# A change to a kernel

A Trainium2 kernel in raw Bass. Each change is traced through the code before it is run; then its result is given, and at the end why.

## The inputs

From the reference program:

~~~python
kernel_name = 'mk_gnn_preln_d4_gnn_r8_1a58f6'
~~~

The reference program's inputs, by name, type and shape:

~~~text
x: float32 [1250, 512]
src: int32 [40000]
dst: int32 [40000]
edge_attr_20: float32 [40000, 20]
edge_attr_4: float32 [40000, 4]
edge_type_32: int32 [40000]
edge_weight: float32 [40000]
edge_weight1: float32 [40000, 1]
L0_gnn_bases: float32 [8, 512, 512]
L0_gnn_w_comp: float32 [32, 8]
L0_gnn_h_bias: float32 [512]
L1_gnn_W1: float32 [512, 512]
L1_gnn_b1: float32 [512]
L1_gnn_W2: float32 [512, 512]
L1_gnn_b2: float32 [512]
L2_gnn_w_in2f_s: float32 [128, 32]
L2_gnn_w_in2f_v: float32 [128, 32]
L2_gnn_W1: float32 [20, 32]
L2_gnn_b1: float32 [32]
L2_gnn_W2: float32 [32, 192]
L2_gnn_b2: float32 [192]
L2_gnn_w_f2o1_s: float32 [64, 128]
L2_gnn_w_f2o1_v: float32 [64, 128]
L2_gnn_w_f2o2_s: float32 [128, 128]
L2_gnn_w_f2o2_v: float32 [128, 128]
L3_gnn_label: int32 [1]
L3_gnn_W1_l: float32 [512, 512]
L3_gnn_W1_r: float32 [512, 512]
L3_gnn_b1: float32 [512]
L3_gnn_W2_l: float32 [512, 512]
L3_gnn_W2_r: float32 [512, 512]
L3_gnn_b2: float32 [512]
~~~

## The kernel

This version passes the check below. Parts that the changes do not touch are left out, as marked.

~~~python
import concourse.bass as bass
from concourse import mybir
from contextlib import ExitStack
P = 128
NODES, FEAT, EDGES = 1250, 512, 40000
BLOCKS = -(-NODES // P)
LAST = NODES - (BLOCKS - 1) * P
HALF = BLOCKS // 2
KIN = FEAT // P
CHUNKS = 320
REAL_CHUNKS = -(-EDGES // P)
TAIL = EDGES - (REAL_CHUNKS - 1) * P
BASES, RELS = 8, 32
WIN = 16
WINDOWS = -(-NODES // WIN)
DSTP = WINDOWS * WIN
AWIN = WIN * BLOCKS
FULL_QUADS = REAL_CHUNKS // 4
REST = REAL_CHUNKS - 4 * FULL_QUADS
RING = 8
QUAD = 4
LAPS = REAL_CHUNKS // (4 * RING)
STEPS = 81
PLACES = STEPS * QUAD
RADIALS = -(-STEPS // QUAD)
SLOTS = RADIALS * QUAD * QUAD * P
ROW = 32
ZROW = 128
FILLS = 6
YCOL, RCUT, DSTC, SRCC = 20, 24, 25, 26
RAD, HID = 20, 32
MSG = 256
PADDST = 4096
LOG2 = 0.6931471805599453
IS3 = 3.0 ** -0.5
EPS = 1e-5
NEAR = 31
RING_H = 4
UPPER_FIRST = [9, 5, 6, 7, 8, 0, 1, 2, 3, 4]
ADJ_ORDER = [9, 0, 5, 1, 6, 2, 7, 3, 8, 4]
ETS = 8
SLICES = CHUNKS // QUAD // ETS
NEAR_CHUNKS, SELF = 94, 8
PACK = 1 << 16
OFFSET = 1 << 24
assert EDGES // P + BLOCKS <= PLACES
assert (EDGES - (SELF * BLOCKS - 1) * P) // P + BLOCKS <= STEPS * (QUAD - 1) and SELF * BLOCKS <= STEPS
def rows(n):
    return P if n < BLOCKS - 1 else LAST
class Count:
    def __init__(self):
        self.n = 0
    def up(self):
        self.n = self.n + 1
        return 1
def graph_layers(nc, src, dst, dst_next, etype, norm, attr, x, bases, w_comp, h_bias, g_w1, g_b1, g_w2, g_b2,
# ... lines 57 to 61 left out
    ALU, ACT = mybir.AluOpType, mybir.ActivationFunctionType
    h_rows = nc.dram_tensor("h_rows", (NODES, FEAT), f32).ap()
    x1_rows = nc.dram_tensor("x1_rows", (HALF * P, FEAT), f32).ap()
    slots = nc.dram_tensor("slots", (SLOTS, ROW), f32).ap()
    u_rows = nc.dram_tensor("u_rows", (NODES, P), f32).ap()
    ctx = ExitStack()
    with ctx:
        def sb(scope, name, shape, dt):
            return scope.enter_context(nc.sbuf_tensor(name, shape, dt))
        def sem(name):
            return ctx.enter_context(nc.semaphore(name))
        ident = sb(ctx, "ident", [P, P], f32)
        ones = sb(ctx, "ones", [P, P], f32)
        below = sb(ctx, "below", [P, P], bf16)
        ones_b = sb(ctx, "ones_b", [P, P], bf16)
# ... lines 77 to 147 left out
        SORTED = 6 * CHUNKS
# ... lines 149 to 155 left out
        late = ExitStack()
# ... lines 157 to 171 left out
        u_near = sb(late, "u_near", [P, 2, P], f32r)
        py = sb(late, "py", [P, 2, QUAD, 2 * HID], f32)
        vy = sb(late, "vy", [P, QUAD, 3, HID], f32)
        v_sum = sb(late, "v_sum", [P, QUAD, HID], f32)
        sw = sb(late, "sw", [P, QUAD, HID], f32)
        yr = sb(late, "yr", [P, 2, QUAD * QUAD, 4], f32)
        msg = sb(late, "msg", [P, 2, QUAD, MSG], f32)
        hot = sb(late, "hot", [P, 2, QUAD, P], f32)
        soft = sb(late, "soft", [P, 2, QUAD * P], f32)
        hid = sb(late, "hid", [P, 2, QUAD * P], f32)
        wa = sb(late, "wa", [P, KIN, FEAT], f32)
        seg_i = sb(late, "seg_i", [1, PLACES], i32)
        wb = sb(late, "wb", [P, KIN, FEAT], f32)
        b_a = sb(late, "b_a", [P, FEAT], f32)
        b_b = sb(late, "b_b", [P, FEAT], f32)
        ws_t = sb(late, "ws_t", [P, HID], f32)
        wv_t = sb(late, "wv_t", [P, HID], f32)
        at = sb(late, "at", [P, 2, QUAD, QUAD, ROW], f32)
        agg = sb(late, "agg", [P, BLOCKS * MSG], f32)
        flat = sb(late, "flat", [P, 14 * P], f32)
        low = sb(late, "low", [P, 2, FEAT], f32)
        src_of = sb(late, "src_of", [P, 2, QUAD * QUAD, 1], i32)
        at_t = sb(late, "at_t", [P, QUAD * P], f32)
        iota_h = sb(late, "iota_h", [P, P], f32)
        w1_blk = sb(late, "w1_blk", [P, P], f32)
        w2_blk = sb(late, "w2_blk", [P, QUAD * P], f32)
        b1_c = sb(late, "b1_c", [P, 1], f32)
        b2_f = sb(late, "b2_f", [3, 2, P], f32)
        b2_r = sb(late, "b2_r", [3, P], bf16)
        b2_p = sb(late, "b2_p", [3, 3, P], bf16)
        ident_b = sb(late, "ident_b", [P, P], bf16)
        dst_b = sb(late, "dst_b", [P, QUAD, 1], bf16)
        row_neg = sb(late, "row_neg", [P, 1], f32)
        seg_k = sb(late, "seg_k", [1, BLOCKS], f32)
        late.close()
        seg_f, seg_g = (t[0:1, 0:PLACES] for t in (at_t, flat))
        os_t, ov_t, qs_t, qv_t = (flat[:, P * i:P * (i + 1)] for i in range(4))
        agg_t = flat[:, 4 * P:8 * P].rearrange("p (a j n) -> p a j n", a=2, j=2)
        ssp = flat[:, 8 * P:14 * P].rearrange("p (a j n) -> p a j n", a=2, j=3)
        sv_t = at[:, :, :, :, :].rearrange("p a s c w -> p a s (c w)")
        u_out = agg[:, BLOCKS * P:2 * BLOCKS * P].rearrange("p (n f) -> p n f", f=P)
        w1_t = [xt[:, 0, :], xt[:, 1, :], z[:, 3, 4, 0:FEAT], z[:, 3, 5, 0:FEAT]]
        ps_all = ctx.enter_context(nc.psum_tensor("ps", [P, 8, 512], f32))
        ps = [ps_all[:, i, :] for i in range(8)]
        acc = ps_all[:, 3:8, :].rearrange("p i n -> p (i n)")
        def semaphores(names):
            return [sem(n) for n in names.split()]
# ... lines 219 to 243 left out
        h_row, tr_pe, ht_ok, lin_pe, hi_ok, agg_pe, pr_pe, out_ok = semaphores(
            "h_row tr_pe ht_ok lin_pe hi_ok agg_pe pr_pe out_ok")
        u_pe, u_ev, t_pe, t_act, h_pe, h_act, h_ok, w_pe, y_ok, p_ok, v_ok, m_ok, m_pe, agg_ok, pre_ok = semaphores(
            "u_pe u_ev t_pe t_act h_pe h_act h_ok w_pe y_ok p_ok v_ok m_ok m_pe agg_ok pre_ok")
        q_t, q_ev, q_o, q_act, q_ok, q_pe, q_x = semaphores("q_t q_ev q_o q_act q_ok q_pe q_x")
        dve_o, act_o = semaphores("dve_o act_o")
        at_free, near_pe, near_ev = semaphores("at_free near_pe near_ev")
        ld_w1, ld_mu, ld_w3, ld_w4, ld_w5, ld_next, split_ok = semaphores("ld_w1 ld_mu ld_w3 ld_w4 ld_w5 ld_next split_ok")
        RANK_PACE, RANK_BEHIND = HALF - 1, 1
        COUNTS, FIRST_COUNT = HALF + 2, BLOCKS
        TURN = (5, 4)
        OCT = 2 * QUAD
        OCTS = REAL_CHUNKS // OCT
        LOW_OCT, LOW_STEP = ((BASES + 2) * KIN + 3 - FIRST_COUNT) * COUNTS // OCT, 2
        LAST_ORDER = [HALF - 1, 0, 1, 2, 3]
        assert REAL_CHUNKS == OCTS * OCT + 1 and LOW_OCT + HALF * LOW_STEP < OCTS
        assert FIRST_COUNT + -(-REAL_CHUNKS // COUNTS) <= (2 * BASES - 1) * KIN
        REAL_QUADS = -(-REAL_CHUNKS // QUAD)
        ATT_DONE = [16 * len([t for t in range(REAL_CHUNKS) if t // QUAD % 2 == par]) for par in range(2)]
        def steps(eng, n, first, last, body, skip=0):
            for i in range(skip, first):
                body(i)
            with eng.Fori(first, n - last) as i:
                body(i)
            for i in range(n - last, n):
                body(i)
        def valid(st):
            return not isinstance(st, int) or 0 <= st < STEPS
        FIRST_BODY = (-QUAD, -1, 0, QUAD)
        def message_steps(eng, body, first=-QUAD):
            for st in range(first, 8):
                body(st, st // QUAD, st % 2, st % 8)
            with eng.Fori(1, STEPS // 8) as i:
                for s8 in range(8):
                    body(i * 8 + s8, i * 2 + s8 // QUAD, s8 % 2, s8)
            for st in range(STEPS // 8 * 8, STEPS):
                body(st, st // QUAD, st % 2, st % 8)
        def more(r):
            return not isinstance(r, int) or r < RADIALS
        def loaded(r, rpar):
            return (r - rpar) * 8 + 16
        def lap16(st, s):
            return 2 * (st - s) + 16 * (s // 8) + 16
        def lap_u(st, s, columns):
            return 2 * columns * (st - s) + 16 * columns
        def in_reg(eng, value):
            return value if isinstance(value, int) else eng.to_reg(value)
        def after(eng, s, value):
            if not isinstance(value, int) or value > 0:
                eng.wait_ge(s, value)
        block = ctx.enter_context(nc.Block())
        @block.sync
        def _(sp):
# ... lines 297 to 319 left out
            def attributes(g, par, lap):
                after(sp, st_att[par], 16 * QUAD * lap)
                sp.dma_start(att[:, par, :, :], attr[:, bass.ds(g * QUAD, QUAD), :]).then_inc(ld_att[par], 16)
            def attribute_pair(i):
                for par in range(2):
                    attributes(2 * i + par, par, i)
# ... lines 326 to 331 left out
            for c in range(QUAD):
                h = slice(HID * c, HID * (c + 1))
                sp.dma_start(w1_blk[HID * c:HID * c + RAD, h], m_w1).then_inc(ld_mp, 16)
                sp.dma_start(w2_blk[h, P * c:P * (c + 1)], m_w2).then_inc(ld_mp, 16)
                sp.dma_start(b1_c[h, :], m_b1).then_inc(ld_mp, 16)
            sp.dma_start(b2_f[:, 0, :], m_b2.to_broadcast([3, P])).then_inc(ld_mp, 16)
            def sorted_quad(qn, par):
                if not isinstance(qn, int) or qn >= 2:
                    sp.wait_ge(at_free, qn - 1)
                    sp.wait_ge(t_pe, qn - 1)
                    sp.wait_ge(y_ok, qn - 1)
                sp.dma_start(at[:, par, :, :, :].rearrange("p s c w -> p (s c w)"),
                             slots[bass.ds(qn * QUAD * QUAD * P, QUAD * QUAD * P), :].rearrange(
                                 "(p t) w -> p (t w)", p=P)).then_inc(ld_at[par], 16)
            for qn in range(2):
                sorted_quad(qn, qn)
            sp.wait_ge(u_ev, BLOCKS)
            sp.dma_start(os_t[0:2 * HID, :], m_os).then_inc(ld_mq, 16)
            for i in range(2):
                sp.dma_start(ov_t[2 * HID * i:2 * HID * (i + 1), :], m_ov).then_inc(ld_mq, 16)
            sp.dma_start(qs_t, m_qs).then_inc(ld_mq, 16)
            sp.dma_start(qv_t, m_qv).then_inc(ld_mq, 16)
# ... lines 354 to 358 left out
            def sorted_pair(i):
                for par in range(2):
                    sorted_quad(2 * i + par, par)
# ... lines 362 to 373 left out
        def _(act):
            def normed_rows(k, i, n, src_t, to):
                r = rows(n)
                act.wait_ge(ln_rs, BLOCKS * k + i + 1)
                return nc.scalar.activation(to, src_t[0:r, n, :], ACT.Relu, bias=nmr[0:r, n:n + 1], scale=rstd[0:r, n:n + 1])
            def std_of(k, i, n):
                r = rows(n)
                act.wait_ge(ln_stat, BLOCKS * k + i + 1)
                nc.scalar.activation(std[0:r, n:n + 1], mv[0:r, n, 1:2], ACT.Sqrt, bias=epsb[0:r, :]).then_inc(ln_std, 1)
            def row_slot(q, n):
                after(act, tr_pe, q - RING_H + 1)
                return hr[0:rows(n), q % RING_H, :]
            def evacuate_transposed(q, n):
                r = rows(n)
                act.wait_ge(tr_pe, q + 1)
                nc.scalar.activation(ht[:, :, n * P:n * P + r],
                                     ps[TURN[q % 2]][:, :].rearrange("p (k c) -> p k c", k=KIN)[:, :, 0:r], ACT.Copy)\
                    .then_inc(ht_ok, 1)
            def upper_part(p, n, scale=1.0):
                r = rows(n)
                act.wait_ge(lin_pe, p + 1)
                nc.scalar.activation(hs[0:r, n, :], ps[6 + p % 2][0:r, :], ACT.Copy, scale=scale).then_inc(hi_ok, 1)
            act.wait_ge(const, 1)
            def clear(to, n):
                nc.scalar.activation(to, epsb[:, :].to_broadcast([P, n]), ACT.Copy, scale=0.0).then_inc(z_zero_a, 1)
# ... lines 399 to 414 left out
            def base_tile(use, k):
                if use:
                    act.wait_ge(tile_pe, (use - 1) * KIN + k + 1)
                act.dma_start(base_t[:, k, :], bases[use % BASES, k * P:(k + 1) * P, :]).then_inc(ld_base[k], 16)
# ... lines 419 to 512 left out
            def radial(st, r, par, s8):
# ... lines 514 to 516 left out
                    act.wait_ge(act_o, 3 * (r + 1) + 3)
                    nc.scalar.activation(hot_u[:, :], at_t[:, :], ACT.Relu, bias=1.0, scale=-1.0).then_inc(near_ev, 1)
                if more(r + 1) and s8 % QUAD == 3:
                    half = (s8 // QUAD + 1) % 2 * QUAD
                    act.wait_ge(near_pe, 2 * (r + 1) + 2)
                    after(act, m_ok, st - 3)
                    nc.scalar.activation(u[:, half:half + QUAD, 0, :], ps[2].rearrange("p (s f) -> p s f", f=P), ACT.Copy)\
                        .then_inc(near_ev, 1)
                if valid(st + 1):
                    rn, rpar = (r + (s8 + 1) // QUAD - s8 // QUAD, (s8 + 1) // QUAD % 2)
                    act.wait_ge(w_pe, st + 2)
                    act.wait_ge(y_ok, rn + 1)
                    after(act, m_ok, st)
                    for c in range(QUAD):
                        q = (s8 + 1) % QUAD * QUAD + c
                        last = nc.scalar.activation(py[:, 1 - par, c, :], ps[1 - par][:, c * P:c * P + 2 * HID],
                                                    ACT.Copy, scale=yr[:, rpar, q, 0:1])
                    last.then_inc(p_ok, 1)
                if more(r + 1) and s8 % QUAD == 0:
                    act.wait_ge(t_pe, r + 2)
                    after(act, h_pe, r + 1)
                    nc.scalar.activation(at_t[:, :], ps[2][:, :], ACT.Copy).then_inc(t_act, 1)
                if more(r + 1) and s8 % QUAD == 1:
                    act.wait_ge(h_pe, r + 2)
                    after(act, h_ok, r + 1)
                    nc.scalar.activation(soft[:, 1, :], ps[2][:, :], ACT.Relu, bias=b1_c[:, :])
                    nc.scalar.activation(soft[:, 0, :], ps[2][:, :], ACT.Abs, bias=b1_c[:, :]).then_inc(act_o, 1)
                    act.wait_ge(act_o, 3 * (r + 1) + 1)
                    nc.scalar.activation(soft[:, 0, :], soft[:, 0, :], ACT.Exp, scale=-1.0).then_inc(act_o, 1)
                    act.wait_ge(act_o, 3 * (r + 1) + 2)
                    nc.scalar.activation(soft[:, 0, :], soft[:, 0, :], ACT.Ln, bias=1.0).then_inc(h_act, 1)
# ... lines 548 to 553 left out
            act.wait_ge(ld_mq, 16 * 5)
            scale_f = (2 * HID) ** -0.5
            n_o = Count()
            n_o.n = 3 * RADIALS
# ... lines 558 to 607 left out
        def _(pool):
# ... lines 609 to 617 left out
            nc.gpsimd.memset(ones[:, :], 1.0)
            nc.gpsimd.memset(ones_b[:, :], 1.0)
            nc.gpsimd.memset(epsb[:, :], EPS)
            nc.gpsimd.memset(slot_i[:, :], 0)
# ... lines 622 to 629 left out
            def copy_indices(at_chunk, par):
                nc.gpsimd.tensor_copy(idx[:, par, :], src_i[:, bass.ds(at_chunk, 2 * RING)]).then_inc(idx_ok, 1)
# ... lines 632 to 647 left out
            def rest_of_program(skip):
# ... lines 649 to 679 left out
                nc.gpsimd.memset(w1_blk[:, :], 0.0)
                nc.gpsimd.memset(w2_blk[:, :], 0.0).then_inc(cnt_zero, 1)
                pool.wait_ge(st_u, 16 * BLOCKS)
                def gather_dst(st, par, s8):
# ... lines 684 to 730 left out
        def _(pe):
            mm = nc.tensor.matmul
            pe.wait_ge(const, 2)
            pe.wait_ge(win_out, 1)
            mm(ps[5][:, 0:CHUNKS], ones[0:1, :], win_f, start=True, stop=True).then_inc(win_pe, 1)
            pe.wait_ge(cnt_in, 1)
            mm(ps[6][0:1, 0:1], inside[:, 0:1], ones[:, 0:1], start=True, stop=True).then_inc(cnt_pe, 1)
            def spread_types(i):
                j, half = i // 2, i % 2
                mm(ps[3 + half][:, :], et_sel[:, j, :, :].rearrange("p q r -> p (q r)"), et_b[:, half * 4 * P:(half + 1) * 4 * P],
                   start=True, stop=True).then_inc(et_pe, 1)
# ... lines 742 to 746 left out
            for i in range(2 * SLICES):
                j, half = i // 2, i % 2
                if i == BLOCKS:
                    pe.wait_ge(cnt_in, 3)
                    mm(ps[6][0:1, 1:BLOCKS + 2], ones[:, 0:1], near_n[:, :], start=True, stop=True).then_inc(cnt_pe, 1)
                pe.wait_ge(et_hot, i + 1)
                if i >= 6:
# ... lines 754 to 764 left out
            def add_edges(bank, h_slot, s_of):
                for k in range(KIN):
                    last = mm(bank[:, k * P:(k + 1) * P], gath[:, h_slot, k * P:(k + 1) * P],
                              s_of.rearrange("p b d -> p (b d)"), start=True, stop=True)
                return last
            def edge_ring(i, first, chunks=RING):
                for slot in range(chunks):
                    if slot % QUAD == 0:
                        pe.wait_ge(spread_ok, i * 2 + slot // QUAD + 1)
                    pe.wait_ge(gathered[slot], i * 16 + 16)
                    if not first:
                        pe.wait_ge(z_add, i * RING + slot - RING + 2)
                    add_edges(ps[slot], slot, spread[:, slot // QUAD, slot % QUAD, :, :]).then_inc(z_pe, 1)
            with pe.If(fit == 1):
                edge_ring(0, True)
                with pe.Fori(1, REAL_CHUNKS // RING) as i:
                    edge_ring(i, False)
                edge_ring(REAL_CHUNKS // RING, False, REST)
            with pe.Else():
                with pe.Fori(0, REAL_CHUNKS) as c:
# ... lines 785 to 788 left out
            def layers(upper, lower, graph, near):
                def transpose_rows(q, n, vectors=False):
                    r = rows(n)
                    pe.wait_ge(h_row, q + 1)
                    after(pe, ht_ok, q - 1)
                    bank, h = ps[TURN[q % 2]], hr[0:r, q % RING_H, :]
                    for k in range(KIN):
                        part = h[:, k - 1 + P:FEAT:3] if vectors and k else h[:, k * P:(k + 1) * P]
                        last = nc.tensor.transpose(bank[:, k * P:k * P + r], part, ident[0:r, 0:r])
                    last.then_inc(tr_pe, 1)
                def product(p, q, n, w):
                    r = rows(n)
                    pe.wait_ge(ht_ok, q + 1)
                    after(pe, split_ok, p - 1)
                    for k in range(KIN):
                        last = mm(ps[6 + p % 2][0:r, :], ht[:, k, n * P:n * P + r], w[k], start=(k == 0), stop=(k == KIN - 1))
                    last.then_inc(lin_pe, 1)
                def aggregate(lap, n, bank, order=range(BLOCKS)):
                    r = rows(n)
                    for i, s in enumerate(order):
                        if n == 0:
                            if lap == 0:
                                pe.wait_ge(adj_ok, i + 1)
                            pe.wait_ge(split_ok, lap * BLOCKS + (UPPER_FIRST.index(s) if lap == 0 else i) + 1)
                        for part in (upper, lower):
                            last = mm(bank[0:r, :], graph[0:rows(s), s, n * P:n * P + r], part[0:rows(s), s, :],
                                      start=(i == 0 and part is upper), stop=(i == BLOCKS - 1 and part is lower))
                    last.then_inc(agg_pe, 1)
                def weight(t):
                    return [t[:, k, :] for k in range(KIN)]
# ... lines 819 to 840 left out
                def u_product(n):
                    r = rows(n)
                    pe.wait_ge(ht_ok, 2 * BLOCKS + n + 1)
                    if n == 0:
                        pe.wait_ge(split_ok, 2 * BLOCKS)
                    after(pe, u_ev, n - 1)
                    for j in range(4):
                        last = mm(ps[6 + n % 2][0:r, j * HID:(j + 1) * HID], ht[:, j, n * P:n * P + r],
                                  (ws_t if j == 0 else wv_t)[:, :], start=True, stop=True)
                    last.then_inc(u_pe, 1)
# ... lines 851 to 860 left out
                def load_places(ap):
                    return nc.values_load_multi_w_load_instructions(
                        ap, engines=[mybir.EngineType.PE], min_val=0, max_val=MSG * (BLOCKS - 1),
                        skip_runtime_bounds_check_because="counted on the chip")[1]
                def message(st, r, par, s8):
                    if more(r + 1) and s8 % QUAD == 2:
                        pe.wait_ge(y_ok, r + 2)
                        pe.wait_ge(act_o, 3 * (r + 1) + 1)
                        for q in range(QUAD):
                            last = mm(ps[2][:, q * P:(q + 1) * P], dst_b[:, q, :].broadcast_to([P, P]), ident_b[:, :],
                                      start=True, stop=True)
                        last.then_inc(near_pe, 1)
                    if more(r + 1) and s8 % QUAD == 3:
                        pe.wait_ge(near_ev, 2 * (r + 1) + 1)
                        for q in range(QUAD):
                            for part in range(2):
                                last = mm(ps[2][:, q * P:(q + 1) * P], hot_u[:, q * P:(q + 1) * P], u_near[:, part, :],
                                          start=(part == 0), stop=(part == 1))
                        last.then_inc(near_pe, 1)
                    if valid(st + 1):
                        rn, rpar = (r + (s8 + 1) // QUAD - s8 // QUAD, (s8 + 1) // QUAD % 2)
                        pe.wait_ge(h_ok, rn + 1)
                        after(pe, m_ok, st)
                        q = (s8 + 1) % QUAD
                        mm(ps[1 - par][:, :], ones_b[0:3, :], b2_r[:, :].unsqueeze(1).broadcast_to([3, QUAD, P]),
                           start=True, stop=False)
                        mm(ps[1 - par][:, :], hid[:, rpar, q * P:(q + 1) * P], w2_blk[:, :], start=False, stop=True)\
                            .then_inc(w_pe, 1)
                    if more(r + 1) and s8 % QUAD == 0:
                        rpar = (s8 // QUAD + 1) % 2
                        pe.wait_ge(ld_at[rpar], loaded(r + 1, rpar))
                        after(pe, t_act, r + 1)
                        after(pe, h_act, r + 1)
                        after(pe, near_ev, 2 * (r + 1))
                        for q in range(QUAD):
                            last = nc.tensor.transpose(ps[2][:, q * P:(q + 1) * P],
                                                       at[:, rpar, q, :, :].rearrange("p c w -> p (c w)"), ident[:, :])
                        last.then_inc(t_pe, 1)
                    if more(r + 1) and s8 % QUAD == 1:
                        pe.wait_ge(t_act, r + 2)
                        after(pe, h_act, r + 1)
                        mm(ps[2][:, :], w1_blk[:, :], at_t[:, :], start=True, stop=True).then_inc(h_pe, 1)
                    if valid(st):
                        if near:
# ... lines 905 to 909 left out
                        for c in range(QUAD):
                            last = mm(acc[:, bass.ds(place[c], MSG)], hot[:, par, c, :], msg[:, par, c, :], start=False, stop=False)
                        last.then_inc(m_pe, 1)
                pe.wait_ge(out_ok, 2 * BLOCKS)
# ... lines 914 to 917 left out
                for i in range(3, 8):
                    mm(ps[i], ones_b[0:1, :], agg[0:1, 0:256].bitcast(bf16), start=True, stop=False)
                message_steps(pe, message, 1 - QUAD)
                for i in range(3, 8):
                    last = mm(ps[i], ones_b[0:1, :], agg[0:1, 0:256].bitcast(bf16), start=False, stop=True)
                last.then_inc(m_pe, 1)
                pe.wait_ge(ld_mq, 16 * 5)
                pe.wait_ge(agg_ok, HALF)
                pe.wait_ge(q_x, 1)
                for n in range(-2, BLOCKS + 3):
                    if n + 2 < BLOCKS:
# ... lines 929 to 931 left out
                        for j in range(2):
                            last = nc.tensor.transpose(ps[0][:, j * P:j * P + r],
                                                       agg[0:r, m * MSG + j * P:m * MSG + (j + 1) * P], ident[0:r, 0:r])
                        last.then_inc(q_t, 1)
                    if 0 <= n + 1 < BLOCKS:
# ... lines 937 to 939 left out
                        after(pe, q_act, m)
                        mm(ps[1][:, 0:r], os_t[0:2 * HID, :], agg_t[0:2 * HID, m % 2, 0, 0:r], start=True, stop=True)
                        for c in (1, 0, 2):
                            h = slice(2 * HID * (1 - c % 2), 2 * HID * (2 - c % 2))
                            last = mm(ps[1 if c % 2 else 2][:, (c + 1) * P:(c + 1) * P + r], ov_t[h, :],
                                      agg_t[h, m % 2, (c + 1) // 2, 0:r], start=True, stop=True)
                        last.then_inc(q_o, 1)
                    if 0 <= n < BLOCKS:
                        r = rows(n)
                        pe.wait_ge(q_ok, n + 1)
                        after(pe, q_x, n + 1)
                        mm(ps[3][0:r, 0:P], sv_t[:, n % 2, 0, 0:r], qs_t, start=True, stop=True)
                        for c in range(3):
                            last = mm(ps[3][0:r, (c + 1) * P:(c + 2) * P], sv_t[:, n % 2, c + 1, 0:r], qv_t,
                                      start=True, stop=True)
                        last.then_inc(q_pe, 1)
# ... lines 956 to 961 left out
                for lap in (2, 3):
# ... lines 963 to 972 left out
                    for n in range(BLOCKS):
# ... lines 974 to 976 left out
                        for k in range(KIN):
                            last = mm(ps[2 + n % 2][0:r, :], ht[:, k, n * P:n * P + r], wb[:, k, :],
                                      start=(k == 0), stop=(k == KIN - 1))
                        last.then_inc(pr_pe, 1)
                        if lap == 2 and n:
                            transpose_rows(4 * BLOCKS + n - 1, n - 1)
            def rank(k):
                if k == 0:
                    mm(ps[7][:, 0:1], ones[0:1, :], fit_f[:, :], start=True, stop=True)
                pe.wait_ge(in_ok, k + 1)
                mm(ps[5][:, 0:CHUNKS], below[:, :], in_blk, start=True, stop=True)
                mm(ps[6][:, 0:CHUNKS], ones_b[:, :], in_blk, start=True, stop=True).then_inc(rank_pe, 1)
            def count(t):
                pe.wait_ge(hot_ok, t + 1)
                if t >= 2:
                    pe.wait_ge(a_add, t)
                mm(ps[5 + t % 2][:, 0:AWIN], hot_s[:, t % QUAD, :], hot_d[:, t % QUAD, :], start=True, stop=True)\
                    .then_inc(a_pe, 1)
            def degrees():
                pe.wait_ge(cnt_done, 1)
                for n in range(BLOCKS):
                    r = rows(n)
                    part_of, a = deg_part[n // HALF], n % HALF * P
                    last = mm(ps[7][0:r, n:n + 1], part_of[:, a:a + r], ones[:, 0:1], start=True, stop=True)
                last.then_inc(deg_pe, 1)
            def base_products(between):
                pe.wait_ge(edges_done, 1)
                between(-1)
                def product_of(half, b, k, j):
                    n = half * HALF + j
                    return mm(ps[j][0:rows(n), :], z[:, k, b, n * P:n * P + rows(n)], base_t[:, k, :],
                              start=(b == 0 and k == 0), stop=(b == BASES - 1 and k == KIN - 1))
# ... lines 1009 to 1029 left out
            def rank_and_count(i):
                if i >= RANK_BEHIND and (i - RANK_BEHIND) % RANK_PACE == 0 and (i - RANK_BEHIND) // RANK_PACE < BLOCKS:
                    rank((i - RANK_BEHIND) // RANK_PACE)
                tile, j = i // HALF, i % HALF
                t = (tile - FIRST_COUNT) * COUNTS
                if tile >= FIRST_COUNT:
                    for c in range(t + j * COUNTS // HALF, t + (j + 1) * COUNTS // HALF):
                        if c < REAL_CHUNKS:
                            count(c)
# ... lines 1039 to 1041 left out
            with pe.Else():
                for k in range(BLOCKS):
                    rank(k)
                with pe.Fori(0, REAL_CHUNKS) as c:
                    with pe.Fori(0, WINDOWS) as k:
                        pe.wait_ge(ga_hot, c * WINDOWS + k + 1)
                        mm(ps[5][:, 0:AWIN], hot_s[:, 0, :], hot_d[:, 0, :], start=True, stop=True).then_inc(ga_pe, 1)
                base_products(lambda i: None)
                layers(hs[:, :, :].bitcast(f32), hl[:, :, :].bitcast(f32), adj_any, False)
        @block.vector
        def _(dve):
# ... lines 1053 to 1056 left out
                def stats(i):
                    if i < BLOCKS:
                        n = order[i]
                        ready(n)
                        v.bn_stats(stat6[0:rows(n), n, :], src_t[0:rows(n), n, :]).then_inc(dve_o, n_v.up())
                        at_stat[i] = n_v.n
                    if 1 <= i < BLOCKS + 1:
                        n, r = order[i - 1], rows(order[i - 1])
                        dve.wait_ge(dve_o, at_stat[i - 1])
                        v.bn_aggr(mv[0:r, n, :], stat6[0:r, n, :]).then_inc(ln_stat, 1)
# ... lines 1067 to 1126 left out
            def split_weights():
                dve.wait_ge(wc_up, 1)
                v.tensor_tensor(wc_blk[:, :], wc_blk[:, :], wc_part[:, 0, :], ALU.subtract).then_inc(wc_low, 1)
            def split_rest():
                dve.wait_ge(wc_low, 1)
                dve.wait_ge(wc_up, 2)
                v.tensor_tensor(wc_part[:, 2, :], wc_blk[:, :], wc_part[:, 1, :], ALU.subtract).then_inc(wc_ok, 1)
                dve.wait_ge(ld_norm, 16)
# ... lines 1135 to 1149 left out
            def beside(i):
                if i == 2:
                    split_weights()
                if i >= 3:
                    coefficients(i - 3)
                if i == 4:
                    split_rest()
# ... lines 1157 to 1177 left out
            def load4(ap, most):
                return nc.values_load_multi_w_load_instructions(
                    ap, engines=[mybir.EngineType.DVE], min_val=0, max_val=most,
                    skip_runtime_bounds_check_because="clamped or counted on the chip")[1]
            def make_hit(g, par):
                v.tensor_tensor(hit[:, par, :, :], iota_w[:, :].unsqueeze(1).broadcast_to([P, QUAD, WIN]),
                                offs[:, bass.ds(g * QUAD, QUAD)].unsqueeze(2).broadcast_to([P, QUAD, WIN]),
                                ALU.is_equal).then_inc(hit_ok, 1)
            def make_spread(g, par):
                dve.wait_ge(hit_ok, g + 1)
                v.tensor_tensor(spread[:, par, :, :, :],
                                hit[:, par, :, :].unsqueeze(2).broadcast_to([P, QUAD, BASES, WIN]),
                                coef[:, bass.ds(g * QUAD, QUAD), :].unsqueeze(3).broadcast_to([P, QUAD, BASES, WIN]),
                                ALU.mult).then_inc(spread_ok, 1)
            def add_chunk(t, bank, w):
                dve.wait_ge(z_pe, t + 1)
                dve.wait_ge(z_add, t + 1)
                zw = z[:, :, :, bass.ds(w, WIN)]
                v.tensor_tensor(zw, zw, bank[:, :].rearrange("p (k b d) -> p k b d", k=KIN, b=BASES), ALU.add)\
                    .then_inc(z_add, 1)
            def add_quad(g, par, further, chunks=QUAD):
                w = load4(win_i[0:1, bass.ds(g * QUAD, QUAD)], DSTP - WIN)
                for q in range(chunks):
                    if q == 3 and further:
                        dve.wait_ge(z_pe, g * QUAD + QUAD)
                        make_spread(g + 2, par)
                    add_chunk(g * QUAD + q, ps[par * QUAD + q], w[q])
                    if q == 0 and further:
                        make_hit(g + 2, par)
# ... lines 1207 to 1224 left out
            with dve.Else():
                v.memset(turn[:, 0:1], 0.0).then_inc(g_add, 1)
                with dve.Fori(0, REAL_CHUNKS) as c:
                    v.tensor_scalar(one_off[:, 0:1], dst_i[:, bass.ds(c, 1)], 0.0, None, ALU.add).then_inc(g_o, 1)
                    with dve.Fori(0, WINDOWS) as k:
# ... lines 1230 to 1233 left out
                        v.tensor_tensor(spread[:, 0, 0, :, :],
                                        hit[:, 0, 0, :].unsqueeze(1).broadcast_to([P, BASES, WIN]),
                                        coef[:, bass.ds(c, 1), :].rearrange("p t b -> p (t b)").unsqueeze(2)
                                        .broadcast_to([P, BASES, WIN]), ALU.mult).then_inc(g_spread, 1)
                        dve.wait_ge(g_pe, c * WINDOWS + k + 1)
                        dve.wait_ge(g_add, c * WINDOWS + k + 1)
# ... lines 1240 to 1317 left out
            def make_hot(t, slot):
                v.tensor_scalar(hot_s[:, slot, :], iota_a[:, 0:P], srclo[:, bass.ds(t, 1)], None, ALU.is_equal)
                v.tensor_scalar(hot_d[:, slot, :], iota_a[:, :], acol[:, bass.ds(t, 1)], None, ALU.is_equal)\
                    .then_inc(hot_ok, 1)
            def count_oct(g, further=OCT, chunks=OCT):
                w = load4(win_i[0:1, bass.ds(g * OCT, OCT)], DSTP - WIN)
                for q in range(chunks):
                    t = g * OCT + q
                    dve.wait_ge(a_pe, t + 1)
                    dve.wait_ge(a_add, t + 1)
                    cw = cnt[:, :, bass.ds(w[q], WIN)]
                    v.tensor_tensor(cw, cw, ps[5 + q % 2][:, 0:AWIN].rearrange("p (d s) -> p s d", s=BLOCKS), ALU.add)\
                        .then_inc(a_add, 1)
                    if q < further:
                        make_hot(t + QUAD, q % QUAD)
            def take_low(m):
                r = rows(HALF + m)
                dve.wait_ge(o_free, HALF)
                dve.wait_ge(ld_xl, 16 * HALF)
                dve.wait_ge(ld_xh, 16 * HALF)
                dve.wait_ge(ld_bias, 16)
                v.tensor_tensor(x_low[m], x_low[m], x_add[m], ALU.add).then_inc(low_ok, 1)
                v.tensor_tensor(x_high[m][0:r, :], x_high[m][0:r, :], bias0[0:r, :], ALU.add).then_inc(bias_ok, 1)
                dve.wait_ge(low_ok, m + 1)
                v.tensor_tensor(x_low[m], x_low[m], bias0, ALU.add).then_inc(o_done, 1)
            def sum_blocks():
                for i, (a, b) in enumerate(((0, HALF * P), (HALF * P, NODES))):
                    last = v.tensor_reduce(deg_part[i], cnt[:, :, a:b].rearrange("p s d -> p d s"),
                                           mybir.AxisListType.X, ALU.add)
                last.then_inc(cnt_done, 1)
            shared_waits = n_v.n
            def layers(graph, near):
                n_v.n = shared_waits
                def lower_part(p, n, scale=None):
                    r = rows(n)
                    bank, up = ps[6 + p % 2][0:r, :], hs[0:r, n, :].bitcast(f32)
                    dve.wait_ge(hi_ok, p + 1)
                    if scale is None:
                        v.tensor_tensor(hl[0:r, n, :], bank, up, ALU.subtract).then_inc(split_ok, 1)
                    else:
                        v.scalar_tensor_tensor(hl[0:r, n, :], bank, scale, up, ALU.mult, ALU.subtract).then_inc(split_ok, 1)
                def scaled(n):
                    return dis[0:rows(n), n:n + 1]
# ... lines 1361 to 1363 left out
                def degrees():
                    dve.wait_ge(deg_pe, 1)
                    v.tensor_copy(deg[:, 0:BLOCKS - 1], ps[7][:, 0:BLOCKS - 1])
                    v.tensor_copy(deg[0:LAST, BLOCKS - 1:BLOCKS], ps[7][0:LAST, BLOCKS - 1:BLOCKS]).then_inc(deg_ok, 1)
                    dve.wait_ge(deg_ok, 1)
                    v.tensor_scalar(inv[:, :], deg[:, :], 1.0, None, ALU.max).then_inc(dve_o, n_v.up())
                    dve.wait_ge(dve_o, n_v.n)
                    v.reciprocal(inv[:, :], inv[:, :])
                def taken(n):
                    r = rows(n)
                    if n >= HALF:
                        dve.wait_ge(half_pe, HALF + UPPER_FIRST.index(n))
                        v.tensor_tensor(xs[0:r, n, :], ps[n - HALF][0:r, :], x_high[n - HALF][0:r, :], ALU.add)\
                            .then_inc(o_done, 1)
                        dve.wait_ge(o_done, HALF + UPPER_FIRST.index(n) + 1)
                    else:
                        dve.wait_ge(ld_x1, 16)
                def early_lower(i):
                    if i == 3:
                        degrees()
                    if i == 7:
                        dve.wait_ge(deg_sq, 1)
                        v.reciprocal(dis[:, :], dis[:, :]).then_inc(dis_ok, 1)
                        dve.wait_ge(dis_ok, 1)
                    if i >= 8:
                        lower_part(i - 8, UPPER_FIRST[i - 8], scaled(UPPER_FIRST[i - 8]))
                layernorm(1, xs, taken, between=early_lower, order=UPPER_FIRST)
                for s in range(HALF):
# ... lines 1392 to 1397 left out
                    diag = graph[0:r, above, above * P:above * P + r]
                    v.tensor_tensor(diag, diag.bitcast(f32), ident[0:r, 0:r], ALU.add).then_inc(adj_ok, 1)
                    v.tensor_copy(graph[:, s, :], cnt[:, s, 0:NODES]).then_inc(dve_o, n_v.up())
                    lower_part(HALF + s, UPPER_FIRST[HALF + s], scaled(UPPER_FIRST[HALF + s]))
                    dve.wait_ge(dve_o, n_v.n)
                    diag = graph[0:P, s, s * P:(s + 1) * P]
                    v.tensor_tensor(diag, diag.bitcast(f32), ident[:, :], ALU.add).then_inc(adj_ok, 1)
                def add_bias(read):
                    dve.wait_ge(h_row, read)
                    for n in range(BLOCKS):
                        r = rows(n)
                        last = v.tensor_tensor(xs[0:r, n, :], xs[0:r, n, :], b_b[0:r, :], ALU.add)
                    last.then_inc(dve_o, n_v.up())
                    dve.wait_ge(dve_o, n_v.n)
# ... lines 1412 to 1440 left out
                def second(n):
                    r = rows(n)
                    dve.wait_ge(agg_pe, BLOCKS + n + 1)
                    v.scalar_tensor_tensor(xs[0:r, n, :], ps[(BLOCKS + n) % 4][0:r, :], scaled(n), xs[0:r, n, :],
                                           ALU.mult, ALU.add).then_inc(out_ok, 1)
                    dve.wait_ge(out_ok, BLOCKS + n + 1)
                for n in range(BLOCKS):
                    r = rows(n)
                    second(n)
                    v.bn_stats(stat6[0:r, n, :], xs[0:r, n, :]).then_inc(dve_o, n_v.up())
                    dve.wait_ge(dve_o, n_v.n)
                    v.bn_aggr(mv[0:r, n, :], stat6[0:r, n, :]).then_inc(ln_stat, 1)
                    dve.wait_ge(ln_std, 2 * BLOCKS + n + 1)
                    v.reciprocal(rstd[0:r, n:n + 1], std[0:r, n:n + 1]).then_inc(dve_o, n_v.up())
                    dve.wait_ge(dve_o, n_v.n)
                    v.scalar_tensor_tensor(nmr[0:r, n:n + 1], mv[0:r, n, 0:1], -1.0, rstd[0:r, n:n + 1],
                                           ALU.mult, ALU.mult).then_inc(ln_rs, 1)
                dve.wait_ge(ld_mp, 16 * 13)
                b2, left = b2_f[:, 0, :], b2_f[:, 1, :]
                v.tensor_copy(b2_p[:, 0, :], b2).then_inc(dve_o, n_v.up())
                dve.wait_ge(dve_o, n_v.n)
                v.tensor_tensor(left, b2, b2_p[:, 0, :], ALU.subtract).then_inc(dve_o, n_v.up())
                dve.wait_ge(dve_o, n_v.n)
                v.tensor_copy(b2_p[:, 1, :], left).then_inc(dve_o, n_v.up())
                dve.wait_ge(dve_o, n_v.n)
                v.tensor_tensor(b2_p[:, 2, :], left, b2_p[:, 1, :], ALU.subtract).then_inc(dve_o, n_v.up())
                dve.wait_ge(dve_o, n_v.n)
                v.tensor_scalar(b2_r[:, :], b2_p[:, 0, :], ident[0:3, 0:1], None, ALU.mult).then_inc(dve_o, n_v.up())
                for i in (1, 2):
                    dve.wait_ge(dve_o, n_v.n)
                    v.scalar_tensor_tensor(b2_r[:, :], b2_p[:, i, :], ident[0:3, i:i + 1], b2_r[:, :], ALU.mult, ALU.add)\
                        .then_inc(dve_o, n_v.up())
                dve.wait_ge(dve_o, n_v.n)
                dve.sem_inc(pre_ok, 1)
                v.tensor_copy(ident_b[:, :], ident[:, :])
                dve.wait_ge(u_ev, 1)
                v.tensor_copy(u_near[:, 0, :], u_out[:, 0, :]).then_inc(pre_ok, 1)
                dve.wait_ge(pre_ok, 2)
                v.tensor_tensor(u_near[:, 1, :], u_out[:, 0, :], u_near[:, 0, :].bitcast(f32), ALU.subtract)\
                    .then_inc(pre_ok, 1)
                v.memset(agg[0:1, 0:512], 0.0).then_inc(pre_ok, 1)
                for n in range(BLOCKS):
                    diag = graph[0:rows(n), n, n * P:n * P + rows(n)]
                    last = v.tensor_tensor(diag, diag.bitcast(f32), ident[0:rows(n), 0:rows(n)], ALU.subtract)
                last.then_inc(adj_ok, 1)
                def slot_words(rpar, a, b):
                    return at[:, rpar, :, :, :].rearrange("p s c w -> p (s c) w")[:, :, a:b]
                def messages(st, r, par, s8):
                    first = 0 if near else 1
                    us = u[:, s8, first:first + QUAD, 0:HID]
                    uv = u[:, s8, first:first + QUAD, HID:P].rearrange("p c (y f) -> p c y f", y=3)
                    out_v = msg[:, par, :, 2 * HID:MSG].rearrange("p c (y f) -> p c y f", y=3)
                    w = ps[par][:, :].rearrange("p (c w) -> p c w", c=QUAD)
                    rpar, q = s8 // QUAD % 2, s8 % QUAD * QUAD
                    y = yr[:, rpar, q:q + QUAD, 1:4].unsqueeze(3).broadcast_to([P, QUAD, 3, HID])
                    dve.wait_ge(y_ok, r + 1)
                    after(dve, m_ok, st)
                    if near:
                        dve.wait_ge(near_ev, 2 * (r + 1))
                    dve.wait_ge(u_in[s8], lap_u(st, s8, QUAD - 1 if near else QUAD))
                    v.tensor_tensor(vy[:, :, :, :], uv, y, ALU.mult).then_inc(v_ok, 1)
                    after(dve, m_pe, st - 1)
                    v.tensor_tensor(hot[:, par, :, :], iota_h[:, :].unsqueeze(1).broadcast_to([P, QUAD, P]),
                                    src_of[:, rpar, q:q + QUAD, :].broadcast_to([P, QUAD, P]), ALU.is_equal)
                    dve.wait_ge(v_ok, st * 4 + 1)
                    v.tensor_tensor(v_sum[:, :, :], vy[:, :, 0, :], vy[:, :, 1, :], ALU.add).then_inc(v_ok, 1)
                    dve.wait_ge(p_ok, st + 1)
                    v.tensor_tensor(out_v[:, :, :, HID:2 * HID],
                                    py[:, par, :, HID:2 * HID].unsqueeze(2).broadcast_to([P, QUAD, 3, HID]), uv, ALU.mult)
                    dve.wait_ge(v_ok, st * 4 + 2)
                    v.tensor_tensor(v_sum[:, :, :], v_sum[:, :, :], vy[:, :, 2, :], ALU.add).then_inc(v_ok, 1)
                    v.tensor_tensor(sw[:, :, :], w[:, :, 3 * HID:P], us, ALU.mult).then_inc(v_ok, 1)
                    v.tensor_tensor(msg[:, par, :, 0:HID], py[:, par, :, 0:HID], us, ALU.mult)
                    dve.wait_ge(v_ok, st * 4 + 3)
                    v.tensor_tensor(msg[:, par, :, HID:2 * HID], w[:, :, 2 * HID:3 * HID], v_sum[:, :, :], ALU.mult)
                    dve.wait_ge(v_ok, st * 4 + 4)
                    v.tensor_tensor(out_v[:, :, :, 0:HID], sw[:, :, :].unsqueeze(2).broadcast_to([P, QUAD, 3, HID]), y,
                                    ALU.mult).then_inc(m_ok, 1)
                def message(st, r, par, s8):
                    rpar = (s8 // QUAD + 1) % 2
                    if more(r + 1) and s8 % QUAD == 3:
                        dve.wait_ge(h_act, r + 2)
                        after(dve, w_pe, st - QUAD + 1)
                        v.scalar_tensor_tensor(hid[:, rpar, :], soft[:, 0, :], -LOG2, soft[:, 1, :],
                                               ALU.add, ALU.add).then_inc(h_ok, 1)
                    if valid(st):
                        messages(st, r, par, s8)
                    if more(r + 1) and s8 % QUAD == 0:
                        dve.wait_ge(ld_at[rpar], loaded(r + 1, rpar))
                        after(dve, near_pe, 2 * (r + 1) - 1)
                        v.tensor_copy(dst_b[:, :, :], at[:, rpar, :, 0, DSTC:DSTC + 1].bitcast(i32))
                        if not isinstance(r, int) or r >= 1:
                            dve.wait_ge(m_ok, st)
                            dve.wait_ge(p_ok, st)
                        v.tensor_scalar(src_of[:, rpar, :, :], slot_words(rpar, SRCC, SRCC + 1).bitcast(i32), P - 1, None,
                                        ALU.bitwise_and)
                        v.tensor_tensor(yr[:, rpar, :, :], slot_words(rpar, YCOL, YCOL + 4),
                                        slot_words(rpar, RCUT, RCUT + 1).broadcast_to([P, QUAD * QUAD, 4]), ALU.mult)\
                            .then_inc(y_ok, 1)
                message_steps(dve, message)
# ... lines 1541 to 1543 left out
                dve.wait_ge(ld_mq, 16 * 5)
                v.tensor_scalar(os_t[HID:2 * HID, :], os_t[HID:2 * HID, :], IS3, None, ALU.mult).then_inc(q_x, 1)
                for n in range(-1, BLOCKS + 4):
                    if 0 <= n - 1 < BLOCKS:
# ... lines 1548 to 1634 left out
def kernel(x, src, dst, edge_attr_20, edge_attr_4, edge_type_32, edge_weight, edge_weight1, L0_gnn_bases, L0_gnn_w_comp,
# ... lines 1636 to 1641 left out
    def by_chunks(a, fill=0):
        a = np.asarray(a).reshape(EDGES, -1)
        pad = np.full((CHUNKS * P - EDGES, a.shape[1]), fill, a.dtype)
        return np.concatenate([a, pad]).reshape(CHUNKS, P, -1).transpose(1, 0, 2)
# ... lines 1646 to 1666 left out
    for name, a in arrays.items():
        a = np.ascontiguousarray(a)
        ins[f"in_{name}_dram"] = a
        args[name] = nc.dram_tensor(f"in_{name}_dram", a.shape, mybir.dt.from_np(a.dtype), kind="ExternalInput").ap()
    args["out"] = nc.dram_tensor("out_0_dram", (NODES, FEAT), mybir.dt.float32, kind="ExternalOutput").ap()
# ... lines 1672 to 1675 left out
~~~

## The check

Each version is built for the chip and then run in the instruction-level simulator with its race detector on. The run must end, and the outputs must be finite and agree with the reference within bounds. A version can fail by a data race, a semaphore race, a deadlock, NaN or inf, wrong values, a read of memory that it has not written, or a refusal by the build. The simulator fills memory that was never written with NaN and refuses most reads of bytes that still belong to an earlier tile.

## Change 1, to the kernel above

~~~diff
--- before.py
+++ after.py
@@ -529,7 +529,8 @@
                     after(act, m_ok, st)
                     for c in range(QUAD):
                         q = (s8 + 1) % QUAD * QUAD + c
-                        last = nc.scalar.activation(py[:, 1 - par, c, :], ps[1 - par][:, c * P:c * P + 2 * HID],
+                        at_w = (1 - par) * 2 * P + c % 2 * P
+                        last = nc.scalar.activation(py[:, 1 - par, c, :], ps[c // 2][:, at_w:at_w + 2 * HID],
                                                     ACT.Copy, scale=yr[:, rpar, q, 0:1])
                     last.then_inc(p_ok, 1)
                 if more(r + 1) and s8 % QUAD == 0:
@@ -882,10 +883,15 @@
                         pe.wait_ge(h_ok, rn + 1)
                         after(pe, m_ok, st)
                         q = (s8 + 1) % QUAD
-                        mm(ps[1 - par][:, :], ones_b[0:3, :], b2_r[:, :].unsqueeze(1).broadcast_to([3, QUAD, P]),
-                           start=True, stop=False)
-                        mm(ps[1 - par][:, :], hid[:, rpar, q * P:(q + 1) * P], w2_blk[:, :], start=False, stop=True)\
-                            .then_inc(w_pe, 1)
+                        w_of = slice((1 - par) * 2 * P, (2 - par) * 2 * P)
+                        for half in range(2):
+                            mm(ps[half][:, w_of], ones_b[0:3, :], b2_r[:, :].unsqueeze(1).broadcast_to([3, 2, P]),
+                               start=True, stop=False)
+                        for half in range(2):
+                            h = slice(2 * HID * half, 2 * HID * (half + 1))
+                            last = mm(ps[half][:, w_of], hid[h, rpar, q * P:(q + 1) * P],
+                                      w2_blk[h, 2 * P * half:2 * P * (half + 1)], start=False, stop=True)
+                        last.then_inc(w_pe, 1)
                     if more(r + 1) and s8 % QUAD == 0:
                         rpar = (s8 // QUAD + 1) % 2
                         pe.wait_ge(ld_at[rpar], loaded(r + 1, rpar))
@@ -1490,7 +1496,8 @@
                     us = u[:, s8, first:first + QUAD, 0:HID]
                     uv = u[:, s8, first:first + QUAD, HID:P].rearrange("p c (y f) -> p c y f", y=3)
                     out_v = msg[:, par, :, 2 * HID:MSG].rearrange("p c (y f) -> p c y f", y=3)
-                    w = ps[par][:, :].rearrange("p (c w) -> p c w", c=QUAD)
+                    w = ps_all[:, 0:2, par * 2 * P:(par + 1) * 2 * P].rearrange("p b (c w) -> p b c w", c=2)
+                    us_w = us.rearrange("p (b c) f -> p b c f", b=2)
                     rpar, q = s8 // QUAD % 2, s8 % QUAD * QUAD
                     y = yr[:, rpar, q:q + QUAD, 1:4].unsqueeze(3).broadcast_to([P, QUAD, 3, HID])
                     dve.wait_ge(y_ok, r + 1)
@@ -1509,10 +1516,12 @@
                                     py[:, par, :, HID:2 * HID].unsqueeze(2).broadcast_to([P, QUAD, 3, HID]), uv, ALU.mult)
                     dve.wait_ge(v_ok, st * 4 + 2)
                     v.tensor_tensor(v_sum[:, :, :], v_sum[:, :, :], vy[:, :, 2, :], ALU.add).then_inc(v_ok, 1)
-                    v.tensor_tensor(sw[:, :, :], w[:, :, 3 * HID:P], us, ALU.mult).then_inc(v_ok, 1)
+                    v.tensor_tensor(sw[:, :, :].rearrange("p (b c) f -> p b c f", b=2), w[:, :, :, 3 * HID:P], us_w, ALU.mult)\
+                        .then_inc(v_ok, 1)
                     v.tensor_tensor(msg[:, par, :, 0:HID], py[:, par, :, 0:HID], us, ALU.mult)
                     dve.wait_ge(v_ok, st * 4 + 3)
-                    v.tensor_tensor(msg[:, par, :, HID:2 * HID], w[:, :, 2 * HID:3 * HID], v_sum[:, :, :], ALU.mult)
+                    v.tensor_tensor(msg[:, par, :, HID:2 * HID].rearrange("p (b c) f -> p b c f", b=2), w[:, :, :, 2 * HID:3 * HID],
+                                    v_sum[:, :, :].rearrange("p (b c) f -> p b c f", b=2), ALU.mult)
                     dve.wait_ge(v_ok, st * 4 + 4)
                     v.tensor_tensor(out_v[:, :, :, 0:HID], sw[:, :, :].unsqueeze(2).broadcast_to([P, QUAD, 3, HID]), y,
                                     ALU.mult).then_inc(m_ok, 1)
~~~

### Trace

**Step 1. The hunks.**
- ACT, `radial`: the four `py` activations read `ps[c // 2][:, at_w:at_w + 2 * HID]` instead of `ps[1 - par]`. Touches banks 0 and 1, `py`, `p_ok`.
- PE, `message`: the bias and `hid` matmuls split in two. Each half writes 256 columns, `w_of`, of bank 0 or bank 1. Touches `hid`, `w2_blk`, `b2_r`, `w_pe`.
- DVE, `messages`: `w` becomes a view over banks 0 and 1, columns `par * 256` to `(par + 1) * 256`; `us_w` is a regrouped view of `us`.
- DVE: the `sw` and third `msg` products use the regrouped views; the `v_ok` increments stay.

**Step 2. Do the three engines agree on the addresses?** PE puts chunks 0 and 1 in bank 0 and chunks 2 and 3 in bank 1, at column `(1 - par) * 256`. ACT for c = 3 and par = 1 reads bank 1 at 0 + 128, 64 wide. DVE for the step of parity 0 reads bank b, chunk c at 0 + 128c, with 64:96 and 96:128 inside it. Chunk index is 2b + c, which is how `(b c)` splits `us`, `sw`, `v_sum` and `msg`. The values line up.

**Step 3. Is the halved contraction equal to the old one?** The load `w2_blk[h, P * c:P * (c + 1)]` fills rows 32c to 32c+31 and columns 128c to 128c+127; the pool memset zeroes the rest. Columns 0:256 therefore need only rows 0:64, and columns 256:512 only rows 64:128. The slice `h` takes those rows of `hid` and `w2_blk`, both operands starting at partition 0 or 64. `b2_r` is broadcast twice over 2 × 128 columns. The sums equal the old ones.

**Step 4. Do the accumulation flags survive?** The order is bias to bank 0 with `start=True`, bias to bank 1 with `start=True`, then one accumulating matmul per bank. By the Trainium skill's PSUM page a starting matmul clears the written bits of its whole 2 KiB bank, not the data. The other parity's columns are then already complete, since its second matmul was earlier in the PE's order, so only bits with no further use are lost. The bias matmul itself sets the bits of `w_of`, so the second matmul adds. Closed by issue order on PE, where matmuls complete in program order.

**Step 5. Do two row tiles meet in one bank?** Bank 1 gets the 3-row bias at row 0, then the 64-row product at row 64. Between them stands the bank 0 product on rows 0:64, which shares the bias's row group. The two products that can overlap, rows 0:64 and 64:128, go to different banks. Whether the bias has fully left bank 1 by then is not settled by a stated rule; this remains a minor doubt.

**Step 6. Are the operands legal?** DVE gets one PSUM tensor input per instruction, fp32, with partition plus three free dimensions: bank step 512, chunk step 128, unit step over 32. The second input is SBUF and the output is SBUF. Each matmul writes 256 fp32 in one bank. Nothing illegal appears.

**Step 7. May PE write a bank that ACT is reading? First trips.** At st = -1, s8 = 7, par = 1, so `1 - par` is 0. PE writes columns 0:256 of banks 0 and 1 and raises `w_pe` to 1. Neither the transpose block (s8 % 4 == 0) nor the `w1_blk` block (s8 % 4 == 1) runs, and `valid(-1)` is false, so PE goes on to st = 0.

At st = 0, s8 = 0, par = 0: rn = 0 + 0 - 0 = 0. The waits are `pe.wait_ge(h_ok, rn + 1)`, that is 1, already met for the previous step, and `after(pe, m_ok, st)`, which with value 0 emits no wait. PE then writes columns 256:512 of banks 0 and 1.

ACT at st = -1 waits `act.wait_ge(w_pe, st + 2)`, that is 1, and `y_ok` >= 1, then issues four activations reading bank 0 for c = 0, 1 and bank 1 for c = 2, 3, at columns 0:256. These become ready exactly as PE is free to write the other half of the same banks. No PE wait names `p_ok`. Before the change ACT read `ps[0]` while PE wrote `ps[1]`; now both engines are in both banks, on the same partitions.

**Step 8. Same question for DVE, middle trip.** Take st = 10, par = 0. DVE reads banks 0 and 1, columns 0:256, in the `sw` product and the `msg` product, after `dve.wait_ge(p_ok, st + 1)`, that is 11. It raises `m_ok` to 11 only at the end. PE at st = 10 writes w(11) after `after(pe, m_ok, st)`, m_ok >= 10, which step 9 gave. So PE's write to columns 256:512 may fall during DVE's reads at step 10. Its `h_ok` wait concerns `hid` only. The message matmuls that wait on DVE for step 10 stand later in PE's order, as `valid(st)` comes after `valid(st + 1)`. Nothing orders the two.

ACT at st = 10 waits `w_pe` >= 12 and `m_ok` >= 10, then reads columns 256:512 of both banks. DVE's step-10 reads of columns 0:256 are again unordered with it.

**Step 9. Last trips.** At st = 79 the last weights, w(80), are written with `m_ok` >= 79, while DVE may be in step 79. At st = 80, `valid(81)` is false, so no further write occurs. The overlap therefore spans steps 0 to 79.

**Step 10. Does disjointness of columns save it?** The PSUM page states that two engines on one bank × 32-partition quadrant collide even at disjoint columns, reads against reads included, and that the chip raises an error rather than stalling. All accesses here cover 128 partitions. The hidden lines of `radial` and `message` hold other blocks; inside the blocks of the conflicting accesses the printed waits are complete.

**Step 11. Weighing.** Addresses, contraction, flags and operands hold. What fails is the exclusion that the parity banks gave: the waits still let PE run one step ahead of ACT and DVE, and the step-parity split now lies inside a bank. The first meeting is w(1) against ACT's read of w(0), with no wait between them, repeated on every step; the row-tile doubt of step 5 ranks far below. Forecast: a PSUM bank conflict between PE and ACT, then also DVE, is reported as a race.

Verdict before the run: it fails with a data race (chance of passing: 10 in 100).

### Result

The version failed with a data race.

~~~text
PsumBankConflict: PSUM bank conflict (core 0): Activation READ(ps) and the earlier PE WRITE(ps) both use PSUM bank 0, partitions 0-31, and nothing orders them: the earlier instruction is PE instruction #2846 and engine Activation is only synchronized with PE instructions through #2845.
Prior Instruction I-5681 :  PE Matmult wait:S[h_ok]>=1 out=[dt.float32@ps_set+256:[[4096, 128], [1, 256]]] in=[dt.bfloat16@b2_r_set:[[128, 3], [0, 2], [1, 128]], dt.bfloat16@ones_b_set:[[128, 3], [1, 128]]] start_tensor_calc=True stop_tensor_calc=False tile_size=(32, 128) tile_position=(0, 0) 
Current Instruction I-762 : ACT Activation wait:S[y_ok]>=1 out=[dt.float32@py_set:[[512, 128], [1, 64]]] in=[dt.float32@ps_set:[[4096, 128], [1, 64]], 0, dt.float32@yr_set:[[128, 128], [1, 1]], 0] func=ActivationFunctionType.Copy 
~~~

## Trying a fix

Steps 7 and 10 found it: PE #2846 is the bank 0 bias of w(1) at `ps_set+256`, meeting ACT's w(0) read, synchronized only through #2845. Banks 2 to 7 are used, so PE's `m_ok` wait must rise to `st + 1`, which also closes step 8's DVE pairs.

~~~diff
--- before.py
+++ after.py
@@ -882,5 +882,5 @@
                         rn, rpar = (r + (s8 + 1) // QUAD - s8 // QUAD, (s8 + 1) // QUAD % 2)
                         pe.wait_ge(h_ok, rn + 1)
-                        after(pe, m_ok, st)
+                        after(pe, m_ok, st + 1)
                         q = (s8 + 1) % QUAD
                         w_of = slice((1 - par) * 2 * P, (2 - par) * 2 * P)
~~~

DVE raises `m_ok` to st + 1 after its `p_ok` >= st + 1 wait and its own reads, so w(st + 1) follows both readers of w(st), and ACT's next read follows through `w_pe`. DVE's step st needs only earlier PE work, so no printed cycle appears. The risks are a dependence in a left-out line, above all in the Pool gathers, and the row-tile doubt of step 5, which stays; both look small. Chance of passing: 86 in 100.

The patched version passed the check.

The pass bears out that the raised PE wait removes the reported pair. It does not test the DVE pairs alone, does not settle step 5's row-tile doubt, and the patched version was not run on a chip. The patch cures the fault and keeps the halved products. It gives up writing w(st + 1), and ACT's read of it, beside DVE's step st, so the column halves no longer buffer two steps.

## Why change 1 failed

The deciding rule is on the Trainium skill's PSUM page: two engines on one bank and quadrant collide even at disjoint columns, raising `PSUM_COLLISION` with wrong read data. Before the change `ps[1 - par]` gave each step parity its own bank, and re-use of a bank waited for `m_ok`, which DVE raises only after its wait on `p_ok` and its own reads. On a chip the error would be raised if the two accesses met in time (not run there).

The trace in hindsight. The deciding step is 7: it found the pair that the message reports. Step 8's overlap of PE with DVE follows from the same waits, but the failing run stopped before showing it; the patched version orders it too. Step 5's row-tile doubt stays open: the patched version still issues the 3-row bias and the rows 64:128 product into bank 1, and its pass settles nothing for a chip. Step 10's caveat on left-out lines did not matter for the reported pair. Step 11 goes too far with "repeated on every step" for the PE and ACT pair. Where st % 4 is 2, PE first waits `pe.wait_ge(act_o, 3 * (r + 1) + 1)`, which ACT raises one step earlier, after its reads of w(st), so that write is ordered. Where st % 4 is 0 or 1 no printed wait orders the pair. Where it is 3, PE first waits `pe.wait_ge(near_ev, 2 * (r + 1) + 1)`; whether ACT raises that before or after its reads of w(st) depends on a condition in the left-out lines 514 to 516. The verdict stands.

To carry over. When a double buffer moves from whole PSUM banks to halves of the same banks, recheck every engine pair by bank and quadrant, since waits sized for separate banks leave the halves unordered. Start with the first trip, where a wait on value 0 emits nothing.
